# A change to a kernel

A Trainium2 kernel in Tile. Each change is traced through the code before it is run; then its result is given, and at the end why.

## The inputs

The reference program's inputs, by name, type and shape:

~~~text
x: float32 [8, 256, 1024]
ctx_4096: float32 [8, 256, 1024]
L0_attn_w_qkv: float32 [1024, 1536]
L0_attn_w_o: float32 [1024, 1024]
L0_xattn_Wq: float32 [1024, 1024]
L0_xattn_bq: float32 [1024]
L0_xattn_Wk: float32 [1024, 1024]
L0_xattn_bk: float32 [1024]
L0_ffn_qweight: int32 [8, 1024, 32]
L0_ffn_lut4: float32 [1024, 16]
L0_ffn_lut8: float32 [1024, 256]
L0_ffn_bias: float32 [1024]
~~~

## The kernel

This version passes the check below.

~~~python
from contextlib import ExitStack
import concourse.bass as bass
import concourse.tile as tile
from concourse import mybir
from concourse.bass import ts
from concourse.masks import make_identity
from concourse._compat import with_exitstack
F32 = mybir.dt.float32
BF16 = mybir.dt.bfloat16
I32 = mybir.dt.int32
AF = mybir.ActivationFunctionType
ALU = mybir.AluOpType
AX = mybir.AxisListType
PSUM = bass.MemoryType.PSUM
P = 128
B, S, D = 8, 256, 1024
NT = B * S // P
KC = D // P
NST = S // P
HD = 32
NKV = 8
EPS = 1e-5
EST_T = 64.0
NEG = -3.0e38
ROPE_THETA = 10000.0
def run(steps):
    for _ in steps:
        pass
@with_exitstack
def decoder_layer(
    ctx: ExitStack,
    tc: tile.TileContext,
    x: bass.AP,
    x_t: bass.AP,
    c: bass.AP,
    c_t: bass.AP,
    w_q: bass.AP,
    w_kv: bass.AP,
    w_o: bass.AP,
    wq: bass.AP,
    wk: bass.AP,
    wk_t: bass.AP,
    bq: bass.AP,
    bk: bass.AP,
    qweight: bass.AP,
    lut4: bass.AP,
    lut8: bass.AP,
    f_bias: bass.AP,
    rope: bass.AP,
    bit: bass.AP,
    out: bass.AP,
):
    nc = tc.nc
    const = ctx.enter_context(tc.tile_pool(name="const", bufs=1))
    small = ctx.enter_context(tc.tile_pool(name="small", bufs=4))
    dram = ctx.enter_context(tc.tile_pool(name="dram", bufs=1, space=bass.MemoryType.DRAM))
    p_tp = ctx.enter_context(tc.tile_pool(name="p_tp", bufs=2, space=PSUM))
    def bank(pool, tag, bufs=None):
        return pool.tile([P, 512], F32, tag=tag, name=tag, bufs=bufs)
    ident = const.tile([P, P], F32, name="ident")
    make_identity(nc, ident)
    eps = const.tile([P, 1], F32, name="eps")
    nc.vector.memset(eps, EPS)
    ones = const.tile([P, 1], F32, name="ones")
    nc.vector.memset(ones, 1.0)
    causal = const.tile([P, S], F32, name="causal")
    nc.gpsimd.memset(causal, 0.0)
    nc.gpsimd.affine_select(
        out=causal,
        in_=causal,
        compare_op=ALU.is_ge,
        fill=NEG,
        base=P,
        pattern=[[-1, S]],
        channel_multiplier=1,
    )
    bqk = const.tile([P, 1], F32, name="bqk")
    wkq = const.tile([P, KC], F32, name="wkq")
    norms = const.tile([P, NT], F32, name="norms")
    m_d = dram.tile([KC, P, D + 2], F32, name="m_d")
    wr_d = dram.tile([KC, P, D], F32, name="wr_d")
    wf_d = dram.tile([2, 2, P, 4, 512], F32, name="wf_d")
    u_d = dram.tile([D], F32, name="u_d")
    q_d = [dram.tile([2, P, 4, S], F32, name=f"q_d{b}") for b in range(B)]
    k_d = [dram.tile([P, 2, S], F32, name=f"k_d{b}") for b in range(B)]
    v_d = [dram.tile([P, NST, NKV * HD], F32, name=f"v_d{b}") for b in range(B)]
    h1_d = [dram.tile([P, D], F32, name=f"h1_d{t}") for t in range(NT)]
    h2_d = [dram.tile([P, D], F32, name=f"h2_d{t}") for t in range(NT)]
    def left_side(eng, a11, a12, a21, a22, s1, s2, s3, s4):
        eng.tensor_tensor(s1, a21, a22, ALU.add)
        eng.tensor_tensor(s2, s1, a11, ALU.subtract)
        eng.tensor_tensor(s3, a11, a21, ALU.subtract)
        eng.tensor_tensor(s4, a12, s2, ALU.subtract)
        return [None, a11, a12, s4, a22, s1, s2, s3]
    def right_side(eng, b11, b12, b21, b22, t1, t2, t3, t4):
        eng.tensor_tensor(t1, b12, b11, ALU.subtract)
        eng.tensor_tensor(t2, b22, t1, ALU.subtract)
        eng.tensor_tensor(t3, b22, b12, ALU.subtract)
        eng.tensor_tensor(t4, b21, t2, ALU.subtract)
        return [None, b11, b21, b22, t4, t1, t2, t3]
    def winograd(pool, product, put, add, xbufs=None):
        xb = bank(pool, "x", xbufs)
        product(1, xb, True)
        put(0, 0, xb)
        yield
        zb = bank(pool, "z")
        product(2, zb, True)
        add(0, 0, zb)
        yield
        product(6, xb, False)
        put(0, 1, xb)
        yield
        zb = bank(pool, "z")
        product(5, zb, True)
        put(1, 1, zb)
        yield
        product(7, xb, False)
        add(1, 1, xb)
        yield
        product(3, zb, False)
        add(0, 1, zb)
        yield
        product(4, xb, False)
        put(1, 0, xb)
        yield
    def token_rows(a, w, n=512):
        def product(i, ps, start):
            for k in range(4):
                nc.tensor.matmul(
                    ps[:, :n],
                    lhsT=a[i][:, k, :],
                    rhs=w[i][:, k, :],
                    start=start and k == 0,
                    stop=k == 3,
                    skip_group_check=not start,
                )
        return product
    def weight_rows(w, t):
        def product(i, ps, start):
            for d in range(4):
                for k in range(4):
                    nc.tensor.matmul(
                        ps[:, ts(d, P)],
                        lhsT=w[i][:, k, ts(d, P)],
                        rhs=t[i][:, k, :],
                        start=start and d == 0 and k == 0,
                        stop=k == 3,
                        skip_group_check=True,
                    )
        return product
    def quads(pool, src, tag, width=512):
        t = [pool.tile([P, 4, width], F32, name=f"{tag}{i}", tag=f"{tag}{i}") for i in range(7)]
        for i in (0, 2, 1, 3):
            nc.sync.dma_start(t[i], src[i // 2, i % 2])
        return t
    def right_quads(eng, pool, src, tag, width=512):
        b11, b12, b21, b22, t1, t2, t4 = quads(pool, src, tag, width)
        return right_side(eng, b11, b12, b21, b22, t1, t2, b12, t4)
    def token_sides(side, pool, tag, t):
        s = pool.tile([P, 3, 4, P], F32, tag=tag, name=tag, bufs=1)
        low, high = slice(0, 4), slice(4, 8)
        sums = (s[:, 0], s[:, 1], t[:, 1, low], s[:, 2])
        if side is left_side:
            return side(nc.gpsimd, t[:, 0, low], t[:, 0, high], t[:, 1, low], t[:, 1, high], *sums)
        return side(nc.gpsimd, t[:, 0, low], t[:, 1, low], t[:, 0, high], t[:, 1, high], *sums)
    def transpose_rows(dst, srcs):
        for i, half in ((i, half) for i in range(len(srcs)) for half in range(2)):
            ps = bank(p_tp, "tp")
            for q in range(4):
                nc.tensor.transpose(ps[:, ts(q, P)], srcs[i][:, ts(4 * half + q, P)], ident)
            to = dst[:, i, 4 * half : 4 * half + 4, :].rearrange("p k s -> p (k s)")
            if half:
                nc.vector.tensor_copy(to, ps)
            else:
                nc.scalar.copy(to, ps)
    def layernorm(tiles):
        n = len(tiles)
        mv = small.tile([P, n, 2], F32, tag="mv", name="mv")
        for i, t in enumerate(tiles):
            st = small.tile([P, 2, 6], F32, tag="st", name="st")
            for half in range(2):
                nc.vector.bn_stats(st[:, half, :], t[:, ts(half, 512)])
            nc.vector.bn_aggr(mv[:, i, :], st.rearrange("p a b -> p (a b)"))
        sd = small.tile([P, n], F32, tag="sd", name="sd")
        nc.scalar.activation(sd, mv[:, :, 1], AF.Sqrt, bias=eps)
        rs = small.tile([P, n], F32, tag="rs", name="rs")
        nc.vector.reciprocal(rs, sd)
        for i, t in enumerate(tiles):
            nc.vector.tensor_scalar(
                t, t, mv[:, i, 0:1], rs[:, i : i + 1], op0=ALU.subtract, op1=ALU.mult
            )
    def dequant(pool, bits, planes, lut, width, bufs):
        leaves = 1 << (planes - 1)
        words = width // 32
        for oi in range(KC):
            qw = pool.tile([P, planes, D // 32], I32, tag="qw", name="qw", bufs=bufs)
            nc.sync.dma_start(qw, qweight[:planes, ts(oi, P), :].rearrange("b o w -> o b w"))
            lt = pool.tile([P, leaves, 2], F32, tag="lt", name="lt", bufs=bufs)
            nc.sync.dma_start(lt, lut[ts(oi, P), :].rearrange("o (k two) -> o k two", two=2))
            for i in range(0, D, width):
                m = pool.tile([P, planes, words, 32], I32, tag="m", name="m")
                nc.vector.tensor_tensor(
                    m,
                    qw[:, :, i // 32 : i // 32 + words, None].to_broadcast([P, planes, words, 32]),
                    bits[:, None, None, :].to_broadcast([P, planes, words, 32]),
                    ALU.bitwise_and,
                )
                m3 = m.rearrange("p b w s -> p b (w s)")
                t = pool.tile([P, leaves, width], F32, tag="t", name="t", bufs=bufs)
                nc.scalar.copy(t, lt[:, :, 0:1].to_broadcast([P, leaves, width]))
                nc.vector.copy_predicated(
                    t,
                    m3[:, 0:1, :].to_broadcast([P, leaves, width]),
                    lt[:, :, 1:2].to_broadcast([P, leaves, width]),
                )
                for lev in range(1, planes):
                    step = 1 << lev
                    n = leaves // step
                    nc.vector.copy_predicated(
                        t[:, 0::step, :],
                        m3[:, lev : lev + 1, :].to_broadcast([P, n, width]),
                        t[:, step // 2 :: step, :],
                    )
                nc.sync.dma_start(wr_d[oi, :, i : i + width], t[:, 0, :])
                yield
    def transpose_weights(pool, oi, put):
        row = pool.tile([P, D], F32, tag="row", name="row")
        nc.sync.dma_start(row, wr_d[oi])
        for half in range(2):
            tp = bank(p_tp, "tp")
            for q in range(4):
                nc.tensor.transpose(tp[:, ts(q, P)], row[:, ts(4 * half + q, P)], ident)
            put(tp, half)
    m_stack = ExitStack()
    m_pool = m_stack.enter_context(tc.tile_pool(name="m", bufs=1))
    third = (D + 2) // 3
    def weight_product():
        bq_bc = m_pool.tile([P, D], F32, name="bq_bc")
        nc.sync.dma_start(bq_bc, bq.partition_broadcast(P))
        wide = m_pool.tile([P, D], F32, tag="wide", name="wide")
        nc.sync.dma_start(wide, bk.partition_broadcast(P))
        nc.vector.tensor_tensor_reduce(
            wide, wide, bq_bc, 1.0, 0.0, op0=ALU.mult, op1=ALU.add, accum_out=bqk
        )
        for n in range(3):
            wk_n = m_pool.tile([P, KC, third], F32, tag="wk", name="wk", bufs=2)
            nc.sync.dma_start(wk_n, wk[n])
            for i in range(KC):
                wq_i = m_pool.tile([P, KC, P], F32, tag="wq", name="wq", bufs=2)
                nc.sync.dma_start(wq_i, wq[i])
                yield
                ps = bank(p2, "z")[:, :third]
                for k in range(KC):
                    nc.tensor.matmul(
                        ps,
                        lhsT=wq_i[:, k, :],
                        rhs=wk_n[:, k, :],
                        start=(k == 0),
                        stop=(k == KC - 1),
                    )
                m = m_pool.tile([P, third], F32, tag="m", name="m", bufs=2)
                nc.scalar.copy(m, ps)
                nc.sync.dma_start(m_d[i, :, ts(n, third)], m)
                if n == 2:
                    u = D - 2 * third
                    nc.sync.dma_start(u_d[ts(i, P)].rearrange("(p o) -> p o", o=1), m[:, u : u + 1])
                    wide = m_pool.tile([P, D], F32, tag="wide", name="wide")
                    nc.sync.dma_start(wide, wk_t[ts(i, P), :])
                    nc.vector.tensor_tensor_reduce(
                        wide, wide, bq_bc, 1.0, 0.0, op0=ALU.mult, op1=ALU.add,
                        accum_out=wkq[:, i : i + 1],
                    )
    dq = m_stack.enter_context(tc.tile_pool(name="dq", bufs=1))
    bits = dq.tile([P, 32], I32, name="bits")
    low = dequant(dq, bits, 4, lut4, 128, 2)
    def low_steps(n):
        for _ in range(n):
            next(low, None)
    def low_transposes(oi):
        def put(tp, half):
            stage = dq.tile([P, 4, P], F32, tag="stage", name="stage")
            nc.scalar.copy(stage.rearrange("p q o -> p (q o)"), tp)
            nc.sync.dma_start(wf_d[half, oi // 4, :, :, ts(oi % 4, P)], stage)
        transpose_weights(dq, oi, put)
    s1_stack = ExitStack()
    p1 = s1_stack.enter_context(tc.tile_pool(name="p1", bufs=2, space=PSUM))
    w_pool = s1_stack.enter_context(tc.tile_pool(name="wa", bufs=1, side="right"))
    f_pool = s1_stack.enter_context(tc.tile_pool(name="f", bufs=2, side="right"))
    def tokens_of(b):
        xt = f_pool.tile([P, NST, KC, P], F32, tag="xt", name="xt")
        for st, half in ((0, 0), (0, 1), (1, 1), (1, 0)):
            low_high = slice(4 * half, 4 * half + 4)
            nc.sync.dma_start(xt[:, st, low_high], x_t[b, :, st, low_high])
            if b == 0 and st == 0:
                nc.sync.dma_start(raw_q[2 * half], w_q[half, 0])
        return xt
    raw_q = [w_pool.tile([P, 4, 512], F32, name=f"wq{i}") for i in range(7)]
    xt_0 = tokens_of(0)
    nc.sync.dma_start(raw_q[1], w_q[0, 1])
    nc.sync.dma_start(raw_q[3], w_q[1, 1])
    b11, b12, b21, b22, t1, t2, t4 = raw_q
    w1q = right_side(nc.vector, b11, b12, b21, b22, t1, t2, b12, t4)
    w1kv = right_quads(nc.vector, w_pool, w_kv, "wkv", NKV * HD)
    nc.sync.dma_start(bits, bit)
    cs = f_pool.tile([P, NST, 48], F32, name="cs", bufs=1)
    nc.sync.dma_start(cs, rope.rearrange("(s p) a -> p s a", p=P))
    def rotate(acc, st, jn, to):
        n = HD * 4 * jn
        pairs = acc[:, :n].rearrange("p (r j i two) -> p r j i two", r=4, j=jn, two=2)
        order = "p (j r i two) -> p r j i two" if jn == 4 else "p (r j i two) -> p r j i two"
        ra = f_pool.tile([P, 512], F32, tag="ra", name="ra")
        rb = f_pool.tile([P, 512], F32, tag="rb", name="rb")
        pa, pb = (t[:, :n].rearrange(order, r=4, j=jn, two=2) for t in (ra, rb))
        cos, nsin, sin = (
            cs[:, st : st + 1, None, ts(i, 16)].to_broadcast([P, 4, jn, 16]) for i in range(3)
        )
        nc.vector.tensor_tensor(pa[..., 0], pairs[..., 0], cos, ALU.mult)
        nc.vector.tensor_tensor(pa[..., 1], pairs[..., 1], cos, ALU.mult)
        nc.vector.tensor_tensor(pb[..., 0], pairs[..., 1], nsin, ALU.mult)
        nc.vector.tensor_tensor(pb[..., 1], pairs[..., 0], sin, ALU.mult)
        nc.gpsimd.tensor_tensor(ra[:, :n], ra[:, :n], rb[:, :n], ALU.add)
        def turn():
            tp = bank(p_tp, "tp")
            for j in range(jn):
                nc.tensor.transpose(tp[:, ts(j, P)], ra[:, ts(j, P)], ident)
            tp = tp[:, :n].rearrange("p (j s) -> p j s", j=jn)
            nc.scalar.mul(to, tp, 1.0 / HD**0.5 if jn == 4 else 1.0)
        later.append(turn)
    later = []
    def front(b):
        xt = tokens_of(b) if b else xt_0
        a = token_sides(left_side, f_pool, "sx", xt)
        k_t = f_pool.tile([P, 2, S], F32, tag="k_t", name="k_t", bufs=1)
        v = f_pool.tile([P, NST, NKV * HD], F32, tag="v", name="v", bufs=1)
        q_t = [f_pool.tile([P, 4, S], F32, tag=f"q_t{jb}", name="q_t", bufs=1) for jb in range(2)]
        acc = {}
        def put_q(st, half, ps):
            acc[st, half] = f_pool.tile([P, 512], F32, tag="acc", name="acc", bufs=4)
            nc.scalar.copy(acc[st, half], ps)
            if (st, half) == (1, 0):
                finish_q(st, half)
        def add_q(st, half, ps):
            nc.vector.tensor_tensor(acc[st, half], ps, acc[st, half], ALU.add)
            finish_q(st, half)
        def finish_q(st, half):
            rotate(acc[st, half], st, 4, q_t[half][:, :, ts(st, P)])
        def put_kv(st, half, ps):
            n = NKV * HD
            if half:
                nc.scalar.copy(v[:, st, :], ps[:, :n])
                return
            acc[st] = f_pool.tile([P, 512], F32, tag="acc", name="acc", bufs=4)
            nc.scalar.copy(acc[st][:, :n], ps[:, :n])
            if st == 1:
                rotate(acc[st], st, 2, k_t[:, :, ts(st, P)])
        def add_kv(st, half, ps):
            n = NKV * HD
            to = v[:, st, :] if half else acc[st][:, :n]
            nc.vector.tensor_tensor(to, ps[:, :n], to, ALU.add)
            if not half:
                rotate(acc[st], st, 2, k_t[:, :, ts(st, P)])
        yield from winograd(p1, token_rows(a, w1q), put_q, add_q)
        def keep_q():
            for jb in range(2):
                nc.sync.dma_start(q_d[b][jb], q_t[jb])
        later.append(keep_q)
        yield from winograd(p1, token_rows(a, w1kv, NKV * HD), put_kv, add_kv)
        def keep_kv():
            nc.sync.dma_start(k_d[b], k_t)
            nc.sync.dma_start(v_d[b], v)
        later.append(keep_kv)
    n = 0
    due = []
    for b in range(B):
        for _ in front(b):
            for f in due:
                f()
            due, later[:] = later[:], []
            n += 1
            if n % 3 == 0:
                low_steps(1)
    for f in due + later:
        f()
    s1_stack.close()
    w_pool = ctx.enter_context(tc.tile_pool(name="w", bufs=1, side="right"))
    o_stack = ExitStack()
    p2 = o_stack.enter_context(tc.tile_pool(name="p2", bufs=1, space=PSUM))
    o_pool = o_stack.enter_context(tc.tile_pool(name="o", bufs=2, side="right"))
    a_stack = ExitStack()
    a_pool = a_stack.enter_context(tc.tile_pool(name="a", bufs=2, side="right"))
    fetched = {}
    def fetch_qkv(b):
        k_t = a_pool.tile([P, 2, S], F32, tag="k_t", name="k_t")
        nc.sync.dma_start(k_t, k_d[b])
        q_t = []
        for jb in range(2):
            t = a_pool.tile([P, 4, S], F32, tag="q_t", name="q_t", bufs=3)
            nc.sync.dma_start(t, q_d[b][jb])
            q_t.append(t)
        v = a_pool.tile([P, NST, NKV * HD], F32, tag="v", name="v")
        nc.sync.dma_start(v, v_d[b])
        fetched[b] = q_t, k_t, v
    fetch_qkv(0)
    w2 = right_quads(nc.gpsimd, w_pool, w_o, "w")
    o_ts = {}
    class Visit:
        def __init__(self, b, jb, st, j0, nj):
            self.b, self.jb, self.st, self.j0, self.nj = b, jb, st, j0, nj
            self.nk = P * (st + 1)
        def scores(self):
            q_t, k_t, self.v = fetched[self.b]
            self.ps = [p2.tile([P, 2, 512], F32, tag=f"sc{i}", name="sc") for i in range(2)]
            for j in range(self.nj):
                for r in range(4):
                    rows = slice(HD * r, HD * r + HD)
                    nc.tensor.matmul(
                        self.ps[r // 2][:, r % 2, j * self.nk : (j + 1) * self.nk],
                        lhsT=q_t[self.jb][rows, self.j0 + j, ts(self.st, P)],
                        rhs=k_t[rows, self.jb, : self.nk],
                        start=True,
                        stop=True,
                    )
        def softmax(self):
            n, nk = 2 * self.nj, self.nk
            self.pr = []
            for half in range(2):
                pr = a_pool.tile([P, n, nk], F32, tag="pr", name="pr", bufs=4)
                nc.vector.tensor_tensor(
                    pr,
                    self.ps[half].rearrange("p r (j t) -> p (r j) t", t=nk),
                    causal[:, None, S - nk :].to_broadcast([P, n, nk]),
                    ALU.add,
                )
                nm = small.tile([P, n], F32, tag="nm", name="nm")
                nc.vector.tensor_reduce(nm, pr, AX.X, ALU.max, negate=True)
                sums = small.tile([P, n], F32, tag="sums", name="sums")
                for i in range(n):
                    nc.scalar.activation(
                        pr[:, i, :],
                        pr[:, i, :],
                        AF.Exp,
                        bias=nm[:, i : i + 1],
                        accum_out=sums[:, i : i + 1],
                    )
                rsum = small.tile([P, n], F32, tag="rsum", name="rsum")
                nc.vector.reciprocal(rsum, sums)
                nc.gpsimd.tensor_tensor(
                    pr, pr, rsum[:, :, None].to_broadcast([P, n, nk]), ALU.mult
                )
                self.pr.append(pr)
        def turn(self, half):
            st, nj = self.st, self.nj
            if half == 0:
                self.pt = a_pool.tile([P, st + 1, 4, nj, P], F32, tag="pt", name="pt")
            blocks = self.pr[half].rearrange("p n (k s) -> p (n k) s", s=P)
            for i in range(2):
                tp = bank(p_tp, "tp")
                for q in range(4):
                    nc.tensor.transpose(tp[:, ts(q, P)], blocks[:, 4 * i + q, :], ident)
                to = self.pt[:, :, 2 * half + i, :, :]
                src = tp.rearrange("p (j k s) -> p k j s", j=nj, k=st + 1)
                if st:
                    nc.scalar.copy(to, src)
                else:
                    nc.vector.tensor_copy(to, src)
        def values(self):
            b, st, nj = self.b, self.st, self.nj
            pv = bank(p_tp, "tp")[:, : nj * P]
            for kt in range(st + 1):
                for r in range(4):
                    nc.tensor.matmul(
                        pv[HD * r : HD * r + HD, :],
                        lhsT=self.v[:, kt, ts(4 * self.jb + r, HD)],
                        rhs=self.pt[:, kt, r, :, :],
                        start=(kt == 0),
                        stop=(kt == st),
                        tile_position=(0, HD * r),
                    )
            j = 4 * self.jb + self.j0
            nc.scalar.copy(o_ts[b][:, st, j : j + nj, :].rearrange("p k s -> p (k s)"), pv)
    def project(b):
        a = token_sides(left_side, o_pool, "so", o_ts.pop(b))
        tiles = []
        for st in range(NST):
            t = o_pool.tile([P, D], F32, tag="h", name="h", bufs=4)
            nc.sync.dma_start(t, x[ts(NST * b + st, P), :])
            tiles.append(t)
        def add(st, half, ps):
            to = tiles[st][:, ts(half, 512)]
            nc.vector.tensor_tensor(to, ps, to, ALU.add)
        yield from winograd(p2, token_rows(a, w2), add, add)
        layernorm(tiles)
        for st in range(NST):
            nc.sync.dma_start(h1_d[NST * b + st], tiles[st])
        yield
    product = weight_product()
    def products(n):
        for _ in range(n):
            next(product, None)
            yield
    def weights_turned(n):
        for _ in range(n):
            low_transposes(turned[0])
            turned[0] += 1
            yield
    turned = [0]
    mw = []
    def cross_weights():
        m_stack.close()
        pool = ctx.enter_context(tc.tile_pool(name="mq", bufs=1))
        quad = {}
        for kh, dh in ((0, 0), (0, 1), (1, 1), (1, 0)):
            quad[dh, kh] = t = pool.tile([P, 4, 512], F32, name=f"m{dh}{kh}")
            nc.sync.dma_start(
                t, m_d[4 * kh : 4 * kh + 4, :, ts(dh, 512)].rearrange("k p c -> p k c")
            )
        sums = [pool.tile([P, 4, 512], F32, name=f"ms{i}") for i in range(3)]
        a21 = quad[1, 0]
        mw.extend(
            left_side(
                nc.gpsimd, quad[0, 0], quad[0, 1], a21, quad[1, 1], sums[0], sums[1], a21, sums[2]
            )
        )
    ROUNDS = [(jb, *r) for jb in range(2) for r in ((0, 0, 4), (1, 0, 2), (1, 2, 2))]
    visits = [Visit(b, *r) for b in range(B) for r in ROUNDS]
    EACH = len(ROUNDS)
    LAG = 2
    todo = iter(())
    left, portions = 0, 1
    def fill():
        nonlocal left, portions
        n = -(-left // portions)
        for _ in range(n):
            next(todo, None)
        left, portions = left - n, portions - 1
    def chain(*its):
        for it in its:
            yield from it
    todo, left, portions = products(12), 12, 2 * (EACH + LAG)
    for k in range(len(visits) + LAG):
        b = k // EACH
        if k < len(visits):
            if k % EACH == 0:
                o_ts[b] = o_pool.tile([P, NST, KC, P], F32, tag="o_t", name="o_t")
            visits[k].scores()
        if k >= LAG:
            visits[k - LAG].values()
        if k >= EACH and k % EACH == LAG:
            run(todo)
            parts, left = [project(b - 1)], 8
            if b <= 4:
                parts.append(products(3 if b < 4 else 4))
                left += 3 if b < 4 else 4
            if 3 <= b <= 5:
                parts.append(weights_turned(3 if b < 5 else 2))
                left += 3 if b < 5 else 2
            todo, portions = chain(*parts), 2 * EACH
            if b == 3:
                assert next(low, None) is None
            if b == 6:
                cross_weights()
        if k < len(visits):
            visits[k].softmax()
            if k % EACH == 1 and b + 1 < B:
                fetch_qkv(b + 1)
        fill()
        if k % 2 == 0:
            low_steps(3)
        if 1 <= k <= len(visits):
            visits[k - 1].turn(0)
        fill()
        if 1 <= k <= len(visits):
            visits[k - 1].turn(1)
    run(todo)
    a_stack.close()
    s3_stack = ExitStack()
    c1_pool = s3_stack.enter_context(tc.tile_pool(name="c1", bufs=1))
    u_bc = c1_pool.tile([P, D], F32, name="u_bc")
    nc.sync.dma_start(u_bc, u_d.partition_broadcast(P))
    h = {}
    q2s = {}
    softs = {}
    def fetch_h(b):
        h[b] = []
        for st in range(NST):
            t = c1_pool.tile([P, D], F32, tag="h", name="h", bufs=6)
            nc.sync.dma_start(t, h1_d[NST * b + st])
            h[b].append(t)
    def q_project(b):
        h_t = c1_pool.tile([P, NST, KC, P], F32, tag="h_t", name="h_t")
        transpose_rows(h_t, h[b])
        t = token_sides(right_side, c1_pool, "th", h_t)
        q2 = c1_pool.tile([P, KC, S], F32, tag="q2", name="q2")
        q2s[b] = q2
        def put(dh, st, ps):
            to = q2[:, 4 * dh : 4 * dh + 4, ts(st, P)]
            bias = wkq[:, 4 * dh : 4 * dh + 4, None].to_broadcast([P, 4, P])
            nc.vector.tensor_tensor(to, ps.rearrange("p (d s) -> p d s", d=4), bias, ALU.add)
        def add(dh, st, ps):
            to = q2[:, 4 * dh : 4 * dh + 4, ts(st, P)]
            nc.vector.tensor_tensor(to, ps.rearrange("p (d s) -> p d s", d=4), to, ALU.add)
        return winograd(p3, weight_rows(mw, t), put, add, 2)
    def score(b):
        ct_b = c_pool.tile([P, KC, S], F32, tag="ct_b", name="ct_b")
        nc.sync.dma_start(ct_b, c_t[b])
        scale = 1.0 / D**0.5
        q2 = q2s.pop(b)
        softs[b] = []
        for st in range(NST):
            ps = bank(p3, "sc", 1)
            for d in range(KC):
                nc.tensor.matmul(
                    ps[:, :S],
                    lhsT=q2[:, d, ts(st, P)],
                    rhs=ct_b[:, d, :],
                    start=(d == 0),
                    stop=(d == KC - 1),
                )
            uh = c_pool.tile([P, D], BF16, tag="junk", name="uh")
            own = small.tile([P, 1], F32, tag="own", name="own")
            nc.vector.tensor_tensor_reduce(
                uh, h[b][st], u_bc, 1.0, bqk, op0=ALU.mult, op1=ALU.add, accum_out=own
            )
            nm = small.tile([P, 1], F32, tag="nm2", name="nm2")
            nc.vector.tensor_reduce(nm, ps[:, :S], AX.X, ALU.max)
            nc.vector.tensor_tensor(nm, nm, own, ALU.add)
            nc.vector.tensor_tensor(nm, own, nm, ALU.subtract)
            nc.vector.tensor_scalar(nm, nm, scale, None, ALU.mult)
            pr = c_pool.tile([P, S], F32, tag="pr2", name="pr2", bufs=2)
            sm = small.tile([P, 1], F32, tag="sm2", name="sm2")
            nc.scalar.activation(pr, ps[:, :S], AF.Exp, bias=nm, scale=scale, accum_out=sm)
            rsum = small.tile([P, 1], F32, tag="rs2", name="rs2")
            nc.vector.reciprocal(rsum, sm)
            softs[b].append((pr, rsum))
    def values(b):
        c_b = c_pool.tile([P, NST, D], F32, tag="c_b", name="c_b")
        nc.sync.dma_start(c_b, c[b].rearrange("(c p) d -> p c d", p=P))
        tiles = h[b]
        for st, (pr, rsum) in enumerate(softs.pop(b)):
            tp = bank(p_tp, "tp")
            for q in range(NST):
                nc.tensor.transpose(tp[:, ts(q, P)], pr[:, ts(q, P)], ident)
            pt = c_pool.tile([P, S], F32, tag="pt2", name="pt2", bufs=2)
            nc.scalar.copy(pt, tp[:, :S])
            for half in range(2):
                ps = bank(p3, "pv", 2)
                for q in range(NST):
                    nc.tensor.matmul(
                        ps,
                        lhsT=pt[:, ts(q, P)],
                        rhs=c_b[:, q, ts(half, 512)],
                        start=(q == 0),
                        stop=(q == NST - 1),
                    )
                to = tiles[st][:, ts(half, 512)]
                nc.vector.scalar_tensor_tensor(to, ps, rsum, to, op0=ALU.mult, op1=ALU.add)
        layernorm(tiles)
        for st in range(NST):
            nc.sync.dma_start(h2_d[NST * b + st], tiles[st])
    def feed_forward(b):
        tiles = h.pop(b)
        h_t = c_pool.tile([P, NST, KC, P], F32, tag="h_t2", name="h_t2")
        transpose_rows(h_t, tiles)
        a = token_sides(left_side, c_pool, "sf", h_t)
        for st, t in enumerate(tiles):
            sq = c_pool.tile([P, D], BF16, tag="junk", name="sq")
            i = NST * b + st
            nc.scalar.activation(sq, t, AF.Square, accum_out=norms[:, i : i + 1])
            nc.gpsimd.tensor_tensor(t, t, bias_bc, ALU.add)
        def add(st, half, ps):
            to = tiles[st][:, ts(half, 512)]
            nc.vector.tensor_tensor(to, ps, to, ALU.add)
        yield from winograd(p3, token_rows(a, wf), add, add, 2)
        layernorm(tiles)
        for st in range(NST):
            nc.sync.dma_start(out[ts(NST * b + st, P), :], tiles[st])
    fetch_h(0)
    run(project(B - 1))
    o_stack.close()
    p3 = s3_stack.enter_context(tc.tile_pool(name="p3", bufs=1, space=PSUM))
    c_pool = s3_stack.enter_context(tc.tile_pool(name="c", bufs=1, side="right"))
    bias_bc = c_pool.tile([P, D], F32, name="bias_bc")
    nc.sync.dma_start(bias_bc, f_bias.partition_broadcast(P))
    for i in range(B + 1):
        if i + 1 < B:
            fetch_h(i + 1)
        for n, _ in enumerate(q_project(i) if i < B else range(4)):
            if n == 3 and i > 0:
                values(i - 1)
        if i == 0:
            wf = right_quads(nc.gpsimd, w_pool, wf_d, "w")
        if i < B:
            score(i)
        if i > 0:
            run(feed_forward(i - 1))
    s3_stack.close()
    late = ctx.enter_context(tc.tile_pool(name="late", bufs=1))
    p4 = ctx.enter_context(tc.tile_pool(name="p4", bufs=2, space=PSUM))
    high = late.tile([P, NT], I32, name="high")
    nc.vector.tensor_scalar(high, norms, EST_T * EST_T, None, ALU.is_gt)
    most = late.tile([P, 1], F32, name="most")
    nc.vector.tensor_reduce(most, high, AX.X, ALU.max)
    ps = bank(p4, "mm")
    nc.tensor.matmul(ps[:1, :1], lhsT=most, rhs=ones, start=True, stop=True)
    count = late.tile([1, 1], I32, name="count")
    nc.vector.tensor_copy(count, ps[:1, :1])
    found = nc.values_load(count[:1, :1], min_val=0, max_val=P)
    with tc.If(found > 0):
        with tc.tile_pool(name="d", bufs=1, side="right") as d_pool:
            bits_h = d_pool.tile([P, 32], I32, name="bits_h")
            nc.sync.dma_start(bits_h, bit)
            bias_h = d_pool.tile([P, D], F32, name="bias_h")
            nc.sync.dma_start(bias_h, f_bias.partition_broadcast(P))
            wh = [d_pool.tile([P, D], F32, name=f"wh{k}") for k in range(KC)]
            def put(tp, half):
                for q in range(4):
                    nc.scalar.copy(wh[4 * half + q][:, ts(oi, P)], tp[:, ts(q, P)])
            run(dequant(d_pool, bits_h, 8, lut8, 64, 1))
            for oi in range(KC):
                transpose_weights(d_pool, oi, put)
            for t in range(NT):
                hh = d_pool.tile([P, D], F32, tag="hh", name="hh")
                nc.sync.dma_start(hh, h2_d[t])
                h_t = d_pool.tile([P, 1, KC, P], F32, tag="h_t", name="h_t")
                transpose_rows(h_t, [hh])
                nc.vector.tensor_tensor(hh, hh, bias_h, ALU.add)
                for half in range(2):
                    ps = bank(p4, "mm")
                    for k in range(KC):
                        nc.tensor.matmul(
                            ps,
                            lhsT=h_t[:, 0, k, :],
                            rhs=wh[k][:, ts(half, 512)],
                            start=(k == 0),
                            stop=(k == KC - 1),
                        )
                    to = hh[:, ts(half, 512)]
                    nc.vector.tensor_tensor(to, ps, to, ALU.add)
                layernorm([hh])
                y = d_pool.tile([P, D], F32, tag="y", name="y")
                nc.sync.dma_start(y, out[ts(t, P), :])
                nc.vector.copy_predicated(y, high[:, t : t + 1].to_broadcast([P, D]), hh)
                nc.sync.dma_start(out[ts(t, P), :], y)
def _rope_table(np):
    inv_freq = (1.0 / ROPE_THETA ** (np.arange(0, HD, 2, dtype=np.float32) / np.float32(HD))).astype(
        np.float32
    )
    angles = np.arange(S, dtype=np.float32)[:, None] * inv_freq[None, :]
    cos, sin = np.cos(angles), np.sin(angles)
    return np.concatenate([cos, -sin, sin], axis=1).astype(np.float32)
def kernel(**inputs):
    import numpy as np
    import concourse.bacc as bacc
    from concourse.bass_utils import run_bass_kernel_spmd
    given = {k: np.asarray(v) for k, v in inputs.items()}
    x, c = given["x"], given["ctx_4096"]
    bit = np.left_shift(np.uint32(1), np.arange(32, dtype=np.uint32)).view(np.int32)
    w_qkv = given["L0_attn_w_qkv"]
    w_o = given["L0_attn_w_o"].reshape(2, 4, 4, HD, D).transpose(0, 2, 1, 3, 4).reshape(D, D)
    wk = given["L0_xattn_Wk"]
    wk_bk = np.concatenate([wk, given["L0_xattn_bk"][:, None], np.zeros((D, 1), np.float32)], axis=1)
    def blocks(w):
        return w.reshape(2, 4, P, 2, -1).transpose(0, 3, 2, 1, 4)
    def pieces(w, n, width):
        return w.reshape(KC, P, n, width).transpose(2, 1, 0, 3)
    arrays = {
        "x": x.reshape(B * S, D),
        "x_t": x.reshape(B, NST, P, KC, P).transpose(0, 4, 1, 3, 2),
        "c": c,
        "c_t": c.reshape(B, S, KC, P).transpose(0, 3, 2, 1),
        "w_q": blocks(w_qkv[:, :D]),
        "w_kv": blocks(w_qkv[:, D:]),
        "w_o": blocks(w_o),
        "wq": pieces(given["L0_xattn_Wq"], KC, P),
        "wk": pieces(wk_bk, 3, (D + 2) // 3),
        "wk_t": wk.T,
        "bq": given["L0_xattn_bq"],
        "bk": given["L0_xattn_bk"],
        "qweight": given["L0_ffn_qweight"],
        "lut4": given["L0_ffn_lut4"],
        "lut8": given["L0_ffn_lut8"],
        "f_bias": given["L0_ffn_bias"],
        "rope": _rope_table(np),
        "bit": np.tile(bit, (P, 1)),
    }
    arrays = {f"in_{k}": np.ascontiguousarray(v) for k, v in arrays.items()}
    nc = bacc.Bacc("TRN2", target_bir_lowering=False, num_devices=1)
    args = [
        nc.dram_tensor(k, v.shape, mybir.dt.from_np(v.dtype), kind="ExternalInput").ap()
        for k, v in arrays.items()
    ]
    out = nc.dram_tensor("out", (B * S, D), F32, kind="ExternalOutput").ap()
    with tile.TileContext(nc, schedule_with_timeline_sim=True) as tc:
        decoder_layer(tc, *args, out)
    r = run_bass_kernel_spmd(nc, [arrays], core_ids=[0])
    return r.results[0]["out"].reshape(B, S, D)
~~~

## The check

Each version is built for the chip and then run in the instruction-level simulator with its race detector on. The run must end, and the outputs must be finite and agree with the reference within bounds. A version can fail by a data race, a semaphore race, a deadlock, NaN or inf, wrong values, a read of memory that it has not written, or a refusal by the build. The simulator fills memory that was never written with NaN and refuses most reads of bytes that still belong to an earlier tile. Tile gives a tile its slot at its first write; tiles of one tag take their slots in the order in which the code first writes them, while other ready work may be reordered; a deadlock over slots is found when the kernel is built. The race detector takes semaphore waits and drains, with what follows from them, as order. Queue order serves between TensorE's matmuls and transposes, except in the row-tile case below; on another engine it does not order a compute instruction's write after an earlier compute instruction's read, whatever the distance. It also counts as data races, when nothing orders them, two engines on one PSUM bank and 32-partition quadrant, reads included; two matmuls from different row tiles of one tiling mode into one bank and quadrant; and two Pool instructions in which different Q7 cores both read or both write the same 16 partitions, the cores being counted from each operand's start partition. A wait on an engine's compute instruction covers its earlier compute instructions. Most reads of SBUF or PSUM bytes last written under another tensor's name are refused, padding included.

## Change 1, to the kernel above

~~~diff
--- before.py
+++ after.py
@@ -55,12 +55,14 @@
     small = ctx.enter_context(tc.tile_pool(name="small", bufs=4))
     dram = ctx.enter_context(tc.tile_pool(name="dram", bufs=1, space=bass.MemoryType.DRAM))
     p_tp = ctx.enter_context(tc.tile_pool(name="p_tp", bufs=2, space=PSUM))
+    def matmul(*args, **kw):
+        tc.keep_in_program_order(nc.tensor.matmul(*args, **kw))
+    def transpose(*args):
+        tc.keep_in_program_order(nc.tensor.transpose(*args))
     def bank(pool, tag, bufs=None):
         return pool.tile([P, 512], F32, tag=tag, name=tag, bufs=bufs)
     ident = const.tile([P, P], F32, name="ident")
     make_identity(nc, ident)
-    eps = const.tile([P, 1], F32, name="eps")
-    nc.vector.memset(eps, EPS)
     ones = const.tile([P, 1], F32, name="ones")
     nc.vector.memset(ones, 1.0)
     causal = const.tile([P, S], F32, name="causal")
@@ -126,7 +128,7 @@
     def token_rows(a, w, n=512):
         def product(i, ps, start):
             for k in range(4):
-                nc.tensor.matmul(
+                matmul(
                     ps[:, :n],
                     lhsT=a[i][:, k, :],
                     rhs=w[i][:, k, :],
@@ -139,7 +141,7 @@
         def product(i, ps, start):
             for d in range(4):
                 for k in range(4):
-                    nc.tensor.matmul(
+                    matmul(
                         ps[:, ts(d, P)],
                         lhsT=w[i][:, k, ts(d, P)],
                         rhs=t[i][:, k, :],
@@ -167,7 +169,7 @@
         for i, half in ((i, half) for i in range(len(srcs)) for half in range(2)):
             ps = bank(p_tp, "tp")
             for q in range(4):
-                nc.tensor.transpose(ps[:, ts(q, P)], srcs[i][:, ts(4 * half + q, P)], ident)
+                transpose(ps[:, ts(q, P)], srcs[i][:, ts(4 * half + q, P)], ident)
             to = dst[:, i, 4 * half : 4 * half + 4, :].rearrange("p k s -> p (k s)")
             if half:
                 nc.vector.tensor_copy(to, ps)
@@ -181,10 +183,8 @@
             for half in range(2):
                 nc.vector.bn_stats(st[:, half, :], t[:, ts(half, 512)])
             nc.vector.bn_aggr(mv[:, i, :], st.rearrange("p a b -> p (a b)"))
-        sd = small.tile([P, n], F32, tag="sd", name="sd")
-        nc.scalar.activation(sd, mv[:, :, 1], AF.Sqrt, bias=eps)
         rs = small.tile([P, n], F32, tag="rs", name="rs")
-        nc.vector.reciprocal(rs, sd)
+        nc.vector.tensor_scalar(rs, mv[:, :, 1], EPS, -0.5, op0=ALU.add, op1=ALU.pow)
         for i, t in enumerate(tiles):
             nc.vector.tensor_scalar(
                 t, t, mv[:, i, 0:1], rs[:, i : i + 1], op0=ALU.subtract, op1=ALU.mult
@@ -229,7 +229,7 @@
         for half in range(2):
             tp = bank(p_tp, "tp")
             for q in range(4):
-                nc.tensor.transpose(tp[:, ts(q, P)], row[:, ts(4 * half + q, P)], ident)
+                transpose(tp[:, ts(q, P)], row[:, ts(4 * half + q, P)], ident)
             put(tp, half)
     m_stack = ExitStack()
     m_pool = m_stack.enter_context(tc.tile_pool(name="m", bufs=1))
@@ -251,7 +251,7 @@
                 yield
                 ps = bank(p2, "z")[:, :third]
                 for k in range(KC):
-                    nc.tensor.matmul(
+                    matmul(
                         ps,
                         lhsT=wq_i[:, k, :],
                         rhs=wk_n[:, k, :],
@@ -270,6 +270,7 @@
                         wide, wide, bq_bc, 1.0, 0.0, op0=ALU.mult, op1=ALU.add,
                         accum_out=wkq[:, i : i + 1],
                     )
+    product = weight_product()
     dq = m_stack.enter_context(tc.tile_pool(name="dq", bufs=1))
     bits = dq.tile([P, 32], I32, name="bits")
     low = dequant(dq, bits, 4, lut4, 128, 2)
@@ -308,7 +309,7 @@
         n = HD * 4 * jn
         pairs = acc[:, :n].rearrange("p (r j i two) -> p r j i two", r=4, j=jn, two=2)
         order = "p (j r i two) -> p r j i two" if jn == 4 else "p (r j i two) -> p r j i two"
-        ra = f_pool.tile([P, 512], F32, tag="ra", name="ra")
+        ra = f_pool.tile([P, 512], F32, tag="ra", name="ra", bufs=4)
         rb = f_pool.tile([P, 512], F32, tag="rb", name="rb")
         pa, pb = (t[:, :n].rearrange(order, r=4, j=jn, two=2) for t in (ra, rb))
         cos, nsin, sin = (
@@ -322,10 +323,10 @@
         def turn():
             tp = bank(p_tp, "tp")
             for j in range(jn):
-                nc.tensor.transpose(tp[:, ts(j, P)], ra[:, ts(j, P)], ident)
+                transpose(tp[:, ts(j, P)], ra[:, ts(j, P)], ident)
             tp = tp[:, :n].rearrange("p (j s) -> p j s", j=jn)
             nc.scalar.mul(to, tp, 1.0 / HD**0.5 if jn == 4 else 1.0)
-        later.append(turn)
+        later.append((n + 3, turn))
     later = []
     def front(b):
         xt = tokens_of(b) if b else xt_0
@@ -363,23 +364,23 @@
         def keep_q():
             for jb in range(2):
                 nc.sync.dma_start(q_d[b][jb], q_t[jb])
-        later.append(keep_q)
+        later.append((n + 3, keep_q))
         yield from winograd(p1, token_rows(a, w1kv, NKV * HD), put_kv, add_kv)
         def keep_kv():
             nc.sync.dma_start(k_d[b], k_t)
             nc.sync.dma_start(v_d[b], v)
-        later.append(keep_kv)
+        later.append((n + 3, keep_kv))
     n = 0
-    due = []
     for b in range(B):
         for _ in front(b):
-            for f in due:
-                f()
-            due, later[:] = later[:], []
             n += 1
-            if n % 3 == 0:
+            while later and later[0][0] <= n:
+                later.pop(0)[1]()
+            if n % 4 == 0:
                 low_steps(1)
-    for f in due + later:
+            if n == 80:
+                next(product)
+    for _, f in later:
         f()
     s1_stack.close()
     w_pool = ctx.enter_context(tc.tile_pool(name="w", bufs=1, side="right"))
@@ -409,12 +410,12 @@
             self.nk = P * (st + 1)
         def scores(self):
             q_t, k_t, self.v = fetched[self.b]
-            self.ps = [p2.tile([P, 2, 512], F32, tag=f"sc{i}", name="sc") for i in range(2)]
+            self.ps = p2.tile([P, 4, 512], F32, tag="sc", name="sc")
             for j in range(self.nj):
                 for r in range(4):
                     rows = slice(HD * r, HD * r + HD)
-                    nc.tensor.matmul(
-                        self.ps[r // 2][:, r % 2, j * self.nk : (j + 1) * self.nk],
+                    matmul(
+                        self.ps[:, r, j * self.nk : (j + 1) * self.nk],
                         lhsT=q_t[self.jb][rows, self.j0 + j, ts(self.st, P)],
                         rhs=k_t[rows, self.jb, : self.nk],
                         start=True,
@@ -427,7 +428,7 @@
                 pr = a_pool.tile([P, n, nk], F32, tag="pr", name="pr", bufs=4)
                 nc.vector.tensor_tensor(
                     pr,
-                    self.ps[half].rearrange("p r (j t) -> p (r j) t", t=nk),
+                    self.ps[:, 2 * half : 2 * half + 2, :].rearrange("p r (j t) -> p (r j) t", t=nk),
                     causal[:, None, S - nk :].to_broadcast([P, n, nk]),
                     ALU.add,
                 )
@@ -456,7 +457,7 @@
             for i in range(2):
                 tp = bank(p_tp, "tp")
                 for q in range(4):
-                    nc.tensor.transpose(tp[:, ts(q, P)], blocks[:, 4 * i + q, :], ident)
+                    transpose(tp[:, ts(q, P)], blocks[:, 4 * i + q, :], ident)
                 to = self.pt[:, :, 2 * half + i, :, :]
                 src = tp.rearrange("p (j k s) -> p k j s", j=nj, k=st + 1)
                 if st:
@@ -468,7 +469,7 @@
             pv = bank(p_tp, "tp")[:, : nj * P]
             for kt in range(st + 1):
                 for r in range(4):
-                    nc.tensor.matmul(
+                    matmul(
                         pv[HD * r : HD * r + HD, :],
                         lhsT=self.v[:, kt, ts(4 * self.jb + r, HD)],
                         rhs=self.pt[:, kt, r, :, :],
@@ -493,7 +494,6 @@
         for st in range(NST):
             nc.sync.dma_start(h1_d[NST * b + st], tiles[st])
         yield
-    product = weight_product()
     def products(n):
         for _ in range(n):
             next(product, None)
@@ -536,7 +536,8 @@
     def chain(*its):
         for it in its:
             yield from it
-    todo, left, portions = products(12), 12, 2 * (EACH + LAG)
+    run(products(2))
+    todo, left, portions = products(10), 10, 2 * (EACH + LAG)
     for k in range(len(visits) + LAG):
         b = k // EACH
         if k < len(visits):
@@ -549,8 +550,8 @@
             run(todo)
             parts, left = [project(b - 1)], 8
             if b <= 4:
-                parts.append(products(3 if b < 4 else 4))
-                left += 3 if b < 4 else 4
+                parts.append(products(3))
+                left += 3
             if 3 <= b <= 5:
                 parts.append(weights_turned(3 if b < 5 else 2))
                 left += 3 if b < 5 else 2
@@ -578,6 +579,7 @@
     u_bc = c1_pool.tile([P, D], F32, name="u_bc")
     nc.sync.dma_start(u_bc, u_d.partition_broadcast(P))
     h = {}
+    qs = {}
     q2s = {}
     softs = {}
     def fetch_h(b):
@@ -586,10 +588,11 @@
             t = c1_pool.tile([P, D], F32, tag="h", name="h", bufs=6)
             nc.sync.dma_start(t, h1_d[NST * b + st])
             h[b].append(t)
-    def q_project(b):
+    def q_begin(b):
         h_t = c1_pool.tile([P, NST, KC, P], F32, tag="h_t", name="h_t")
         transpose_rows(h_t, h[b])
-        t = token_sides(right_side, c1_pool, "th", h_t)
+        qs[b] = token_sides(right_side, c1_pool, "th", h_t)
+    def q_project(b):
         q2 = c1_pool.tile([P, KC, S], F32, tag="q2", name="q2")
         q2s[b] = q2
         def put(dh, st, ps):
@@ -599,7 +602,7 @@
         def add(dh, st, ps):
             to = q2[:, 4 * dh : 4 * dh + 4, ts(st, P)]
             nc.vector.tensor_tensor(to, ps.rearrange("p (d s) -> p d s", d=4), to, ALU.add)
-        return winograd(p3, weight_rows(mw, t), put, add, 2)
+        return winograd(p3, weight_rows(mw, qs.pop(b)), put, add, 2)
     def score(b):
         ct_b = c_pool.tile([P, KC, S], F32, tag="ct_b", name="ct_b")
         nc.sync.dma_start(ct_b, c_t[b])
@@ -609,7 +612,7 @@
         for st in range(NST):
             ps = bank(p3, "sc", 1)
             for d in range(KC):
-                nc.tensor.matmul(
+                matmul(
                     ps[:, :S],
                     lhsT=q2[:, d, ts(st, P)],
                     rhs=ct_b[:, d, :],
@@ -632,20 +635,25 @@
             rsum = small.tile([P, 1], F32, tag="rs2", name="rs2")
             nc.vector.reciprocal(rsum, sm)
             softs[b].append((pr, rsum))
+    def turn(b):
+        turned = []
+        for pr, rsum in softs[b]:
+            tp = bank(p_tp, "tp")
+            for q in range(NST):
+                transpose(tp[:, ts(q, P)], pr[:, ts(q, P)], ident)
+            pt = c_pool.tile([P, S], F32, tag="pt2", name="pt2", bufs=2)
+            nc.scalar.copy(pt, tp[:, :S])
+            turned.append((pt, rsum))
+        softs[b] = turned
     def values(b):
         c_b = c_pool.tile([P, NST, D], F32, tag="c_b", name="c_b")
         nc.sync.dma_start(c_b, c[b].rearrange("(c p) d -> p c d", p=P))
         tiles = h[b]
-        for st, (pr, rsum) in enumerate(softs.pop(b)):
-            tp = bank(p_tp, "tp")
-            for q in range(NST):
-                nc.tensor.transpose(tp[:, ts(q, P)], pr[:, ts(q, P)], ident)
-            pt = c_pool.tile([P, S], F32, tag="pt2", name="pt2", bufs=2)
-            nc.scalar.copy(pt, tp[:, :S])
+        for st, (pt, rsum) in enumerate(softs.pop(b)):
             for half in range(2):
                 ps = bank(p3, "pv", 2)
                 for q in range(NST):
-                    nc.tensor.matmul(
+                    matmul(
                         ps,
                         lhsT=pt[:, ts(q, P)],
                         rhs=c_b[:, q, ts(half, 512)],
@@ -654,45 +662,59 @@
                     )
                 to = tiles[st][:, ts(half, 512)]
                 nc.vector.scalar_tensor_tensor(to, ps, rsum, to, op0=ALU.mult, op1=ALU.add)
-        layernorm(tiles)
-        for st in range(NST):
+            layernorm(tiles[st : st + 1])
             nc.sync.dma_start(h2_d[NST * b + st], tiles[st])
-    def feed_forward(b):
-        tiles = h.pop(b)
+    fs = {}
+    def f_begin(b):
         h_t = c_pool.tile([P, NST, KC, P], F32, tag="h_t2", name="h_t2")
-        transpose_rows(h_t, tiles)
-        a = token_sides(left_side, c_pool, "sf", h_t)
-        for st, t in enumerate(tiles):
+        transpose_rows(h_t, h[b])
+        fs[b] = token_sides(left_side, c_pool, "sf", h_t)
+        for st, t in enumerate(h[b]):
             sq = c_pool.tile([P, D], BF16, tag="junk", name="sq")
             i = NST * b + st
             nc.scalar.activation(sq, t, AF.Square, accum_out=norms[:, i : i + 1])
             nc.gpsimd.tensor_tensor(t, t, bias_bc, ALU.add)
+    def feed_forward(b):
+        tiles = h.pop(b)
         def add(st, half, ps):
             to = tiles[st][:, ts(half, 512)]
             nc.vector.tensor_tensor(to, ps, to, ALU.add)
-        yield from winograd(p3, token_rows(a, wf), add, add, 2)
-        layernorm(tiles)
-        for st in range(NST):
-            nc.sync.dma_start(out[ts(NST * b + st, P), :], tiles[st])
+            if (st, half) in ((0, 1), (1, 0)):
+                parts[st] += 1
+                if parts[st] == 2 - st:
+                    layernorm(tiles[st : st + 1])
+                    nc.sync.dma_start(out[ts(NST * b + st, P), :], tiles[st])
+        parts = [0, 0]
+        return winograd(p3, token_rows(fs.pop(b), wf), add, add, 2)
+    def beside(steps, **at):
+        for n, _ in enumerate(steps, 1):
+            if f"s{n}" in at:
+                at[f"s{n}"]()
     fetch_h(0)
-    run(project(B - 1))
+    beside(project(B - 1), s4=lambda: q_begin(0))
     o_stack.close()
     p3 = s3_stack.enter_context(tc.tile_pool(name="p3", bufs=1, space=PSUM))
     c_pool = s3_stack.enter_context(tc.tile_pool(name="c", bufs=1, side="right"))
     bias_bc = c_pool.tile([P, D], F32, name="bias_bc")
     nc.sync.dma_start(bias_bc, f_bias.partition_broadcast(P))
-    for i in range(B + 1):
+    for i in range(B):
         if i + 1 < B:
             fetch_h(i + 1)
-        for n, _ in enumerate(q_project(i) if i < B else range(4)):
-            if n == 3 and i > 0:
-                values(i - 1)
         if i == 0:
+            run(q_project(0))
             wf = right_quads(nc.gpsimd, w_pool, wf_d, "w")
-        if i < B:
-            score(i)
-        if i > 0:
-            run(feed_forward(i - 1))
+            score(0)
+            q_begin(1)
+            continue
+        beside(q_project(i), s3=lambda: turn(i - 1), s4=lambda: values(i - 1))
+        f_begin(i - 1)
+        score(i)
+        if i + 1 < B:
+            beside(feed_forward(i - 1), s4=lambda: q_begin(i + 1))
+        else:
+            beside(feed_forward(i - 1), s3=lambda: turn(i), s4=lambda: values(i))
+    f_begin(B - 1)
+    run(feed_forward(B - 1))
     s3_stack.close()
     late = ctx.enter_context(tc.tile_pool(name="late", bufs=1))
     p4 = ctx.enter_context(tc.tile_pool(name="p4", bufs=2, space=PSUM))
@@ -701,7 +723,7 @@
     most = late.tile([P, 1], F32, name="most")
     nc.vector.tensor_reduce(most, high, AX.X, ALU.max)
     ps = bank(p4, "mm")
-    nc.tensor.matmul(ps[:1, :1], lhsT=most, rhs=ones, start=True, stop=True)
+    matmul(ps[:1, :1], lhsT=most, rhs=ones, start=True, stop=True)
     count = late.tile([1, 1], I32, name="count")
     nc.vector.tensor_copy(count, ps[:1, :1])
     found = nc.values_load(count[:1, :1], min_val=0, max_val=P)
@@ -727,7 +749,7 @@
                 for half in range(2):
                     ps = bank(p4, "mm")
                     for k in range(KC):
-                        nc.tensor.matmul(
+                        matmul(
                             ps,
                             lhsT=h_t[:, 0, k, :],
                             rhs=wh[k][:, ts(half, 512)],
~~~

### Trace

**Step 1. The hunks in order.**
- New local helpers `matmul` and `transpose` pass each TensorE instruction to `tc.keep_in_program_order`. `eps` is removed.
- `token_rows`, `weight_rows`, `transpose_rows`, `transpose_weights`, `weight_product`, `scores`, `values` and the late part now use those helpers.
- `layernorm`: `sd` and the Sqrt go; `rs` comes from a Vector add and pow.
- `product = weight_product()` moves up, before `dq`.
- `rotate`: `ra` gets `bufs=4`; `turn` is queued as `(n + 3, turn)`.
- `front`: `keep_q` and `keep_kv` are queued as `(n + 3, …)`. The driver pops entries that are due, calls `low_steps` every fourth step, and calls `next(product)` at 80.
- `Visit`: two `sc0`/`sc1` tiles of two banks become one `sc` tile of four.
- `products`: two run early, then 10, then 3 per block.
- The last stage is split into `q_begin`, `turn`, `f_begin` and `beside`; the layernorms go per row tile.

**Step 2. `layernorm`.** `tensor_scalar(rs, mv[:, :, 1], EPS, -0.5, op0=ALU.add, op1=ALU.pow)` computes (var+eps)^-0.5, the former value. Both operands are in SBUF and both scalars are immediates. `eps` has no other reader in the printed code, so its removal leaves no dangling name.

**Step 3. The early `next(product)`.** Does it touch `p2` before `p2` exists? The generator runs `bq_bc`, `wide`, `wk_n` and `wq_i`, then meets `yield`; `bank(p2, "z")` follows that yield. Winograd yields 7 times and `front` runs it twice, so n goes from 1 to 8·14 = 112, and 80 is reached. The nexts add up to 1 + 2 + 10 + 4·3 = 25, which is 24 yields and the tail. `wkq` and `u_d` are therefore complete.

**Step 4. `low_steps` at a slower rate.** `dequant` has 8·8 = 64 steps. The first stage now gives 112/4 = 28, and ten even k before k=20 give 30, so 58 are done when `assert next(low, None) is None` runs. Does the assert fire? The generator does a bare `yield`, so `next` returns None either way; the assert passes and takes step 59. k=20 and k=22 take steps 60 to 64. Row block 7 is read by `weights_turned` only at b=5, and blocks 0 to 2 at b=3 are long written. This closes on the bare `yield`.

**Step 5. The delayed queue in the first stage.** Which `n` does `later.append((n + 3, turn))` read? `rotate` begins with `n = HD * 4 * jn`, so `n` is local to `rotate`. For jn=4 it is 32·4·4 = 512, and the entry is (515, turn). For jn=2 it is 256, giving (259, turn). In `front`, no assignment to `n` stands at its own level (those in `put_kv` and `add_kv` are local to them), so `keep_q` does get the step counter.

First trips, b=0: step 1 `put_q(0,0)`; step 2 `add_q(0,0)`, where rotate 1 queues (515, turn) at the head. The driver's test `later[0][0] <= n` compares 515 with at most 112. It is false on every trip, first, middle (n=56) and last (n=112). The head is never popped, so `keep_q` and `keep_kv`, though due in time, stay behind it. All entries run in `for _, f in later: f()`, after every product of all eight batches has been written in the code.

**Step 6. What those late calls hold.** Each batch has six rotates: four for q, two for k. Each takes a `ra` tile, and there are four slots. Rotate 1's `ra` is read by the transposes in its `turn`, and a tile is released only after all its accessors. So `ra` 5, first written by `nc.vector.tensor_tensor(pa[..., 0], …)` in `add_kv(0,0)` of batch 0, needs the transposes of `turn` 1.

Could the scheduler hoist those transposes ahead? They depend only on `ra` 1, `ident` and a `tp` slot. But `transpose` calls `tc.keep_in_program_order`, as does every `matmul` of the products. Its body is not printed; by its name, each stays behind the TensorE instructions written earlier. `turn` 1 then stands after all 112 steps' matmuls.

**Step 7. Do those matmuls need the blocked rotate?** The `acc` tag has four slots. Batch 0 makes acc 1 to 4 (q) and 5 and 6 (k). Rotates 1 to 4 finish and free acc 1 to 4. Acc 5 and 6 are written, but rotates 5 and 6 read them in the same Vector instructions that write `ra` 5 and 6, which have no slot. Batch 1 makes acc 7 and 8 in the two slots left. Acc 9, the `put_q(1,1)` of its fourth step, needs acc 5's slot.

That `put_q` is the copy out of the `z` bank of product 5, and product 3 accumulates into that bank. The pool `p1` has two `z` banks, so a later product's `z` tile needs this one released: in batch 1's kv Winograd the second `z` is the fourth of the batch, reusing that slot. Its matmul waits on `put_q(1,1)`, that on acc 5, that on `ra` 5, that on `turn` 1's transposes, which stand behind that matmul. The circle is closed.

**Step 8. Another ring in the same place.** `v` has `bufs=1`, and batch 1's `put_kv` copy needs batch 0's `keep_kv` DMA of `v`. That DMA reads only `v` and could be issued early, so this ring alone does not prove a stop. The `ra` ring does not need it.

**Step 9. Remaining places.** `sc` takes 4 banks, with `x`, `z` and two `tp` making 8, as two tiles of two did. In `scores` the row tile r writes bank r of `sc`, so different row tiles keep separate banks. In the last stage, `q_begin(i + 1)` comes after `q_project(i)` is written, so the single `h_t` and `th` slots are free by then; three batches of `h` fill 6 slots. `turn(b)` writes `pt2` twice with two slots, both read in `values(b)` before the next `turn`. `add` in `feed_forward` counts for st 0: (0,1) once, and `2 - st` = 2, while (0,1) is called by `put` at product 6 and `add` at product 3; for st 1 the single (1,0) call comes last. Each row is then complete.

**Step 10. Weighing.** The shadowed `n` leaves every `turn` until after the stage, while `ra` has four slots and TensorE order is pinned. The cycle runs through slots and so should be found when the kernel is built. Only a looser meaning of `keep_in_program_order` would let the transposes be hoisted. The forecast is a deadlock over the `ra` slots.

Verdict before the run: it deadlocks (chance of passing: 5 in 100).

### Result

The version deadlocked.

~~~text
DeadlockException: Deadlock detected!
Tile wq_1923 (needed by I-1924, InstDMACopy from kernel.py::250) is waiting for a slot of tag 'wq' (without tag= or offset=, a tile's tag is its name) of pool 'm' (bufs=2); all of that tag's slots are held by wq_1188, wq_1909.
Tile wk_3838 (needed by I-3839, InstDMACopy from kernel.py::247) is waiting for a slot of tag 'wk' (without tag= or offset=, a tile's tag is its name) of pool 'm' (bufs=2); all of that tag's slots are held by wk_1186, wk_2233.
Tile ra_309 (needed by I-311, InstTensorTensor from kernel.py::318) is waiting for a slot of tag 'ra' (without tag= or offset=, a tile's tag is its name) of pool 'f' (bufs=4); all of that tag's slots are held by ra_217, ra_255, ra_267, ra_280.
Tile xt_702 (needed by I-703, InstDMACopy from kernel.py::294) is waiting for a slot of tag 'xt' (without tag= or offset=, a tile's tag is its name) of pool 'f' (bufs=2); all of that tag's slots are held by xt_359, xt_533.
Tile sx_538 (needed by I-539, InstTensorTensor from kernel.py::92) is waiting for a slot of tag 'sx' (without tag= or offset=, a tile's tag is its name) of pool 'f' (bufs=1); all of that tag's slots are held by sx_364.
Tile rb_387 (needed by I-390, InstTensorTensor from kernel.py::320) is waiting for a slot of tag 'rb' (without tag= or offset=, a tile's tag is its name) of pool 'f' (bufs=2); all of that tag's slots are held by rb_310, rb_353.
Tile acc_413 (needed by I-414, InstTensorCopy from kernel.py::340) is waiting for a slot of tag 'acc' (without tag= or offset=, a tile's tag is its name) of pool 'f' (bufs=4); all of that tag's slots are held by acc_292, acc_350, acc_378, acc_406.
Tile row_4614 (needed by I-4615, InstDMACopy from kernel.py::228) is waiting for a slot of tag 'row' (without tag= or offset=, a tile's tag is its name) of pool 'dq' (bufs=1); all of that tag's slots are held by row_4533.
If the tiles on a line above must be live at the same time, raise bufs= for their tag or give some of them another tag.
[cut]
~~~

## Trying a fix

Step 5 found it: the `n` local to `rotate` stamps each `turn` 515 or 259 against a counter ending at 112. `ra_309`, waiting on four held `ra` slots, is likely step 6's fifth tile. `rotate` needs another name for its width; `keep_q` and `keep_kv` already read the counter.

~~~diff
--- before.py
+++ after.py
@@ -307,10 +307,10 @@
     nc.sync.dma_start(cs, rope.rearrange("(s p) a -> p s a", p=P))
     def rotate(acc, st, jn, to):
-        n = HD * 4 * jn
-        pairs = acc[:, :n].rearrange("p (r j i two) -> p r j i two", r=4, j=jn, two=2)
+        cols = HD * 4 * jn
+        pairs = acc[:, :cols].rearrange("p (r j i two) -> p r j i two", r=4, j=jn, two=2)
         order = "p (j r i two) -> p r j i two" if jn == 4 else "p (r j i two) -> p r j i two"
         ra = f_pool.tile([P, 512], F32, tag="ra", name="ra", bufs=4)
         rb = f_pool.tile([P, 512], F32, tag="rb", name="rb")
-        pa, pb = (t[:, :n].rearrange(order, r=4, j=jn, two=2) for t in (ra, rb))
+        pa, pb = (t[:, :cols].rearrange(order, r=4, j=jn, two=2) for t in (ra, rb))
         cos, nsin, sin = (
             cs[:, st : st + 1, None, ts(i, 16)].to_broadcast([P, 4, jn, 16]) for i in range(3)
@@ -320,10 +320,10 @@
         nc.vector.tensor_tensor(pb[..., 0], pairs[..., 1], nsin, ALU.mult)
         nc.vector.tensor_tensor(pb[..., 1], pairs[..., 0], sin, ALU.mult)
-        nc.gpsimd.tensor_tensor(ra[:, :n], ra[:, :n], rb[:, :n], ALU.add)
+        nc.gpsimd.tensor_tensor(ra[:, :cols], ra[:, :cols], rb[:, :cols], ALU.add)
         def turn():
             tp = bank(p_tp, "tp")
             for j in range(jn):
                 transpose(tp[:, ts(j, P)], ra[:, ts(j, P)], ident)
-            tp = tp[:, :n].rearrange("p (j s) -> p j s", j=jn)
+            tp = tp[:, :cols].rearrange("p (j s) -> p j s", j=jn)
             nc.scalar.mul(to, tp, 1.0 / HD**0.5 if jn == 4 else 1.0)
         later.append((n + 3, turn))
~~~

With the counter, batch 0's six turns fall due at 4, 7, 8, 9, 11 and 16, `keep_q` at 10 and `keep_kv` at 17. The fifth `ra` is written in step 9, after `turn` 1. The queue stays sorted, and each store follows its turns and precedes the next batch's writes of `q_t`, `k_t` and `v`. The remaining risk is a fault in the later stages, which the first deadlock hid; their slots count out. Chance of passing: 88 in 100.

The patched version was refused by the build.

~~~text
DOES NOT COMPILE: (TensorScalarPtr: I-3119)Source Kernel "kernel:"File "kernel.py",line 187 [INTERNAL_ERROR] [NCC_IXCG864] ISA check failed
 6# 0x00005591BA78959B in bin/walrus_driver
[cut]
~~~

### A second try, on top of the first

The first cause was right: the deadlock is gone, and a second fault that it hid now shows. The build refuses I-3119, a `TensorScalarPtr` at line 187. Counted back from the row load that the first message puts at line 228, line 187 is `nc.vector.tensor_scalar(rs, ..., op1=ALU.pow)` in `layernorm`. Its access patterns are ordinary and the subtract-multiply `tensor_scalar` was in the passing kernel, so `ALU.pow` on the Vector engine is likely what the ISA check refuses. Change 1 put this line in place of Sqrt and reciprocal. A repair must supply 1/sqrt(var + eps) from accepted instructions: the former pair and its `eps` tile. Pow on another engine would be a guess. No other printed line uses `ALU.pow`; the remaining backtrace is cut.

~~~diff
--- before.py
+++ after.py
@@ -64,4 +64,6 @@
     ident = const.tile([P, P], F32, name="ident")
     make_identity(nc, ident)
+    eps = const.tile([P, 1], F32, name="eps")
+    nc.vector.memset(eps, EPS)
     ones = const.tile([P, 1], F32, name="ones")
     nc.vector.memset(ones, 1.0)
@@ -185,5 +187,7 @@
             nc.vector.bn_aggr(mv[:, i, :], st.rearrange("p a b -> p (a b)"))
         rs = small.tile([P, n], F32, tag="rs", name="rs")
-        nc.vector.tensor_scalar(rs, mv[:, :, 1], EPS, -0.5, op0=ALU.add, op1=ALU.pow)
+        sd = small.tile([P, n], F32, tag="sd", name="sd")
+        nc.scalar.activation(sd, mv[:, :, 1], AF.Sqrt, bias=eps)
+        nc.vector.reciprocal(rs, sd)
         for i, t in enumerate(tiles):
             nc.vector.tensor_scalar(
~~~

Every `layernorm` now uses the two instructions that the passing kernel used, so the refused form is absent. `sd` lives only from the Sqrt to the reciprocal, and its four slots form no ring; `eps` and `sd` take the space they took before. The remaining risk lies in lines that code generation had not reached and in the run itself, where the split last stage and the merged `sc` tile have yet to execute. Both count out on paper. Chance of passing: 86 in 100.

The patched version passed the check.

The pass bears out both repairs together: the renamed width keeps the queue on the step counter, and the restored Sqrt and reciprocal pass code generation. The patch cures both faults, though it was not run on a chip. It gives up only the Vector-only `layernorm`. Which property of the pow line the ISA check refused is not settled, and no hunk of change 1 was tested alone.

## Why change 1 failed

A slot returns only after all accesses of its tile; the message names four `ra` tiles that still hold theirs while `ra_309` waits. The last readers of `ra` are the transposes in `turn`, and their keys came from the wrong `n`. The kernel before the change had the local `n` too, but ran `due` one step later without any threshold.

The second fault is of another kind. Ordering a program does not show that each of its instructions can be encoded: the ISA check comes in code generation, which the deadlock kept the build from reaching. There the add-and-pow `tensor_scalar` was refused; likely the pow is the reason, since `tensor_scalar` forms without it pass.

On a chip. The build stops while the instructions are being ordered, so no program exists and nothing reaches a chip.

The trace in hindsight. Step 5 decided the deadlock by finding the shadowed `n`; steps 6 and 7 carried it to the ring.

False: step 9, "(0,1) once". `feed_forward` calls `add` at (0,1) twice, for products 6 and 3, as its own next words say, and `2 - st` = 2 matches.

Step 2 checked the value, the operands and the dangling name of the add and pow, but not whether the build accepts the instruction; the second run refused it. Step 6 took the meaning of `keep_in_program_order` from its name, its body being unprinted; the stop makes that reading likely. The last stage of step 9 first ran in the patched version, which passed as a whole.

To carry over. When a delayed-call queue is keyed by a step counter, check which binding of the counter's name each append reads, since a plain assignment in a function between the append and the counter makes the name local there, and compute the first key with real numbers. Then count the slots of each tile that the delayed calls read. For an instruction form new to the kernel, ask separately whether the build accepts it; the right formula does not show that.
